# A change to a kernel

A Trainium2 kernel in Tile for eight cores. Each change is traced through the code before it is run; then its result is given, and at the end why.

## The inputs

From the reference program:

~~~python
kernel_name = 'mk_decoder_preln_d1_seqx_r8_3c7f6a'
~~~

The reference program's inputs, by name, type and shape, before any split over the cores:

~~~text
x: bfloat16 [64, 128, 128]
ctx_1024: bfloat16 [64, 77, 128]
L0_attn_Wq: bfloat16 [128, 128]
L0_attn_bq: bfloat16 [128]
L0_attn_Wk: bfloat16 [128, 128]
L0_attn_bk: bfloat16 [128]
L0_attn_Wv: bfloat16 [128, 128]
L0_attn_bv: bfloat16 [128]
L0_attn_Wo: bfloat16 [128, 128]
L0_attn_bo: bfloat16 [128]
L0_xattn_Wq: bfloat16 [16, 128, 8]
L0_xattn_bq: bfloat16 [16, 8]
L0_xattn_Wk: bfloat16 [16, 128, 8]
L0_xattn_bk: bfloat16 [16, 8]
L0_xattn_Wv: bfloat16 [16, 128, 8]
L0_xattn_bv: bfloat16 [16, 8]
L0_xattn_Wo: bfloat16 [128, 128]
L0_xattn_bo: bfloat16 [128]
L0_ffn_router_w: bfloat16 [128, 8]
L0_ffn_up_w: bfloat16 [7, 128, 512]
L0_ffn_gate_w: bfloat16 [7, 128, 512]
L0_ffn_down_w: bfloat16 [7, 512, 128]
L0_ffn_shared_up_w: bfloat16 [128, 512]
L0_ffn_shared_gate_w: bfloat16 [128, 512]
L0_ffn_shared_down_w: bfloat16 [512, 128]
~~~

## The kernel

This version passes the check below.

~~~python
import numpy as np
import ml_dtypes
import concourse.bass as bass
from concourse import mybir
from concourse.libnrt import get_dma_mask_from_physical, logical_to_physical_core_id, PhysicalAddress
BF = mybir.dt.bfloat16
F32 = mybir.dt.float32
ACT = mybir.ActivationFunctionType
OP = mybir.AluOpType
AX = mybir.AxisListType
PSUM = bass.MemoryType.PSUM
ALL = ("core_a", "core_b", "hbm")
NB, S, D, H, DH, T = 8, 128, 128, 16, 8, 77
NE, HID = 8, 512
SCALE = DH ** -0.5
def input_shard_spec():
    return {"x": (ALL, None, None), "ctx_1024": (ALL, None, None)}
def _consts():
    p = np.arange(128)
    d = p % 8
    ident = np.eye(128, dtype=np.float32)
    rot_t = np.zeros((128, 128), np.float32)
    for e in range(128):
        if e % 8 < 4:
            rot_t[e + 4, e] = -1.0
        else:
            rot_t[e - 4, e] = 1.0
    ones_m = np.zeros((128, 4, 32), np.float32)
    for j in range(4):
        ones_m[:, j, 8 * j:8 * j + 8] = 1.0
    ones_row = np.ones((128, 256), np.float32)
    cb = np.concatenate([ident, rot_t, ones_m.reshape(128, 128), ones_row], 1).astype(ml_dtypes.bfloat16)
    inv = 1.0 / 10000.0 ** ((d % 4).astype(np.float32) / 4.0)
    ang = inv[:, None].astype(np.float32) * np.arange(128, dtype=np.float32)[None, :]
    hm = np.stack([(p % 32) // 8 == j for j in range(4)], 1).astype(np.float32)
    cf = np.concatenate([np.cos(ang), np.sin(ang), hm], 1).astype(np.float32)
    return cb, cf
def kernel(tc, ins, outs):
    nc = tc.nc
    out = outs[0]
    cb_np, cf_np = _consts()
    cb_d = nc.inline_tensor(cb_np, name="cst_b")
    cf_d = nc.inline_tensor(cf_np, name="cst_f")
    from contextlib import ExitStack
    with ExitStack() as es:
        cp = es.enter_context(tc.tile_pool(name="const", bufs=1))
        wk = es.enter_context(tc.tile_pool(name="work", bufs=2))
        x_sb = cp.tile([128, NB, D], BF, name="x_sb")
        xr = ins["x"][:, :, :].rearrange("b s d -> s b d")
        cb = cp.tile([128, 640], BF, name="cb")
        cf = cp.tile([128, 260], F32, name="cf")
        wq = cp.tile([128, 4, 128], BF, name="wq")
        brow = cp.tile([1, 8, 128], BF, name="brow")
        ctx_sb = cp.tile([T, NB, D], BF, name="ctx_sb")
        xw = cp.tile([128, 4, 128], BF, name="xw")
        rw = cp.tile([128, NE], BF, name="rw")
        upw = cp.tile([128, NE, HID], BF, name="upw")
        gtw = cp.tile([128, NE, HID], BF, name="gtw")
        dnw = cp.tile([128, NE, 4, D], BF, name="dnw")
        def row(eng, i, ap):
            eng.dma_start(brow[:, i], ap.rearrange("(o d) -> o d", o=1))
        nc.sync.dma_start(x_sb[:, 0:2], xr[:, 0:2])
        nc.scalar.dma_start(cb[:], cb_d[:, :])
        nc.sync.dma_start(wq[:, 0], ins["L0_attn_Wq"][:, :])
        nc.sync.dma_start(wq[:, 1], ins["L0_attn_Wk"][:, :])
        row(nc.gpsimd, 0, ins["L0_attn_bq"][:])
        row(nc.gpsimd, 1, ins["L0_attn_bk"][:])
        nc.scalar.dma_start(cf[:], cf_d[:, :])
        nc.sync.dma_start(x_sb[:, 2:8], xr[:, 2:8])
        nc.sync.dma_start(wq[:, 2], ins["L0_attn_Wv"][:, :])
        nc.sync.dma_start(wq[:, 3], ins["L0_attn_Wo"][:, :])
        nc.scalar.preload_act_table_set("natural_log_exp_and_others")
        row(nc.sync, 2, ins["L0_attn_bv"][:])
        row(nc.sync, 3, ins["L0_attn_bo"][:])
        nc.sync.dma_start(ctx_sb[:], ins["ctx_1024"][:, :, :].rearrange("b s d -> s b d"))
        for i, n in enumerate(["Wk", "Wv", "Wq"]):
            nc.gpsimd.dma_start(xw[:, (i + 1) % 3].rearrange("d (h k) -> d h k", h=H), ins["L0_xattn_" + n][:, :, :].rearrange("h d k -> d h k"))
        for i, n in enumerate(["bq", "bk", "bv"]):
            row(nc.sync, 4 + i, ins["L0_xattn_" + n][:, :].rearrange("h k -> (h k)"))
        row(nc.sync, 7, ins["L0_xattn_bo"][:])
        nc.sync.dma_start(xw[:, 3], ins["L0_xattn_Wo"][:, :])
        nc.sync.dma_start(rw[:], ins["L0_ffn_router_w"][:, :])
        nc.sync.dma_start(gtw[:, 7], ins["L0_ffn_shared_gate_w"][:, :])
        nc.sync.dma_start(upw[:, 7], ins["L0_ffn_shared_up_w"][:, :])
        nc.sync.dma_start(dnw[:, 7], ins["L0_ffn_shared_down_w"][:, :].rearrange("(c h) d -> h c d", h=128))
        nc.sync.dma_start(gtw[:, 0:7], ins["L0_ffn_gate_w"][:, :, :].rearrange("e d h -> d e h"))
        nc.sync.dma_start(upw[:, 0:7], ins["L0_ffn_up_w"][:, :, :].rearrange("e d h -> d e h"))
        for e in range(7):
            nc.sync.dma_start(dnw[:, e], ins["L0_ffn_down_w"][e, :, :].rearrange("(c h) d -> h c d", h=128))
        ident, rot2, ones_r = cb[:, 0:128], cb[:, 0:256], cb[:, 384:512]
        rot_t = cb[:, 128:256]
        csT, hm = cf[:, 0:256].rearrange("p (z s) -> p z s", z=2), cf[:, 256:260]
        ones256 = cb[0:1, 384:640]
        wT = cp.tile([128, 6, 128], BF, name="wT")
        bcol = cp.tile([128, 8], F32, name="bcol")
        bcb = cp.tile([128, 6], BF, name="bcb")
        crow = cp.tile([1, 2, 128], BF, name="crow")
        rrow = cp.tile([1, 2, 128], BF, name="rrow")
        x1 = cp.tile([128, NB, D], F32, name="x1")
        x2 = cp.tile([128, NB, D], F32, name="x2")
        yT = cp.tile([128, 3, NB * S], BF, name="yT")
        vm = cp.tile([128, NB, H, 9], BF, name="vm")
        kT = cp.tile([128, NB * S], BF, name="kT")
        qbd = cp.tile([128, 2, 4, NB * S], BF, name="qbd")
        ctxT = cp.tile([128, NB * T], BF, name="ctxT")
        kxT = cp.tile([128, NB * T], BF, name="kxT")
        vx = cp.tile([T, NB, H, 9], BF, name="vx")
        eps = cp.tile([128, 1], F32, name="eps")
        nc.vector.memset(eps[:], 1e-5)
        nc.vector.memset(vm[:, :, :, 8:9], 1.0)
        nc.vector.memset(vx[:, :, :, 8:9], 1.0)
        stage = cp.tile([128, 8, NB * D], BF, name="stage")
        with tc.tile_pool(name="pt", bufs=2, space=PSUM) as pt, tc.tile_pool(name="spool", bufs=2, space=PSUM) as spool, \
                tc.tile_pool(name="opool", bufs=1, space=PSUM) as opool, tc.tile_pool(name="fpool", bufs=1, space=PSUM) as fpool, tc.tile_pool(name="ppool", bufs=4) as ppool:
            one11 = cb[0:1, 384:385]
            def bias_cols(ps, lo, idx):
                for i, bi in enumerate(idx):
                    nc.tensor.matmul(ps[:, lo + i:lo + i + 1], brow[:, bi], one11, start=True, stop=True)
            def wprep_qk():
                wps = pt.tile([128, 512], F32, name="wps", tag="pt")
                nc.tensor.matmul(wps[:, 0:256], wq[:, 0], rot2, start=True, stop=True)
                nc.vector.tensor_copy(wT[:, 0:2].rearrange("p a b -> p (a b)"), wps[:, 0:256])
                nc.tensor.matmul(wps[:, 256:512], wq[:, 1], rot2, start=True, stop=True)
                nc.scalar.copy(wT[:, 2:4].rearrange("p a b -> p (a b)"), wps[:, 256:512])
                bps = pt.tile([128, 512], F32, name="bps", tag="pt")
                bias_cols(bps, 0, [0, 1])
                nc.vector.tensor_copy(bcb[:, 0:2], bps[:, 0:2])
                for w in range(2):
                    nc.tensor.matmul(bps[0:1, 128 + 128 * w:256 + 128 * w], bcb[:, w:w + 1], rot_t, start=True, stop=True)
                nc.vector.tensor_copy(rrow[:].rearrange("p a b -> p (a b)"), bps[0:1, 128:384])
            def wprep_vo():
                wps = pt.tile([128, 512], F32, name="wps2", tag="pt")
                nc.tensor.matmul(wps[:, 0:128], wq[:, 2], ident, start=True, stop=True)
                nc.tensor.matmul(wps[:, 128:256], wq[:, 3], ident, start=True, stop=True)
                nc.scalar.copy(wT[:, 4:6].rearrange("p a b -> p (a b)"), wps[:, 0:256])
            def wprep_x():
                bps = pt.tile([128, 512], F32, name="bps2", tag="pt")
                bias_cols(bps, 0, [4, 5, 2, 6])
                nc.vector.tensor_copy(bcol[:, 4:6], bps[:, 0:2])
                nc.vector.tensor_copy(bcb[:, 4:6], bps[:, 2:4])
                nc.tensor.matmul(bps[0:1, 128:256], bcb[:, 4:5], wT[:, 5], start=True, stop=True)
                nc.tensor.matmul(bps[0:1, 256:384], bcb[:, 5:6], xw[:, 3], start=True, stop=True)
                nc.vector.tensor_tensor(crow[:, 0], bps[0:1, 128:256], brow[:, 3], op=OP.add)
                nc.vector.tensor_tensor(crow[:, 1], bps[0:1, 256:384], brow[:, 7], op=OP.add)
            def layernorm(src, p, ph, y=None):
                mv = wk.tile([128, 2, 2], F32, name="mv", bufs=4)
                st = wk.tile([128, 2, 6], F32, name="st", bufs=4)
                for i in range(2):
                    nc.vector.bn_stats(st[:, i], src[:, 2 * p + i])
                    nc.vector.bn_aggr(mv[:, i], st[:, i])
                lv = wk.tile([128, 2], F32, name="lv", bufs=4)
                nc.scalar.activation(lv[:], mv[:, :, 1], ACT.Ln, bias=eps[:])
                rstd = wk.tile([128, 2], F32, name="rstd", bufs=4)
                nc.scalar.activation(rstd[:], lv[:], ACT.Exp, scale=-0.5)
                if y is None:
                    y = wk.tile([128, 2, D], BF, name="y", bufs=3)
                for i in range(2):
                    nc.vector.tensor_scalar(y[:, i], src[:, 2 * p + i], mv[:, i, 0:1], rstd[:, i:i + 1], op0=OP.subtract, op1=OP.mult)
                tp = pt.tile([128, 512], BF, name="tp", tag="pt")
                for i in range(2):
                    nc.tensor.transpose(tp[:, i * 128:(i + 1) * 128], y[:, i], ident)
                nc.vector.tensor_copy(yT[:, ph, p * 256:(p + 1) * 256], tp[:, 0:256])
                return y
            def masks(ph, p, qr, npool):
                for j in range(4):
                    qo = qbd[:, ph, j, p * 256:(p + 1) * 256]
                    if j < npool:
                        nc.gpsimd.tensor_scalar(qo, qr[:], hm[:, j:j + 1], 1.0, op0=OP.mult, op1=OP.mult)
                    else:
                        nc.vector.tensor_scalar(qo, qr[:], hm[:, j:j + 1], None, op0=OP.mult)
            def prep(p):
                layernorm(x_sb, p, 0)
                ps = slice(p * 256, (p + 1) * 256)
                for w in range(2):
                    qp = pt.tile([128, 2, 256], F32, name="qp", tag="pt")
                    tt = wk.tile([128, 2, 256], BF, name="tt", bufs=4)
                    for z in range(2):
                        nc.tensor.matmul(qp[:, z], (brow if z == 0 else rrow)[:, w], ones256, start=True, stop=False)
                        nc.tensor.matmul(qp[:, z], wT[:, 2 * w + z], yT[:, 0, ps], start=False, stop=True)
                    nc.vector.tensor_tensor(tt[:].rearrange("p z (b s) -> p z b s", b=2), qp[:].rearrange("p z (b s) -> p z b s", b=2),
                                            csT.unsqueeze(2).to_broadcast([128, 2, 2, 128]), op=OP.mult)
                    if w == 0:
                        qr = wk.tile([128, 256], BF, name="qr", bufs=3)
                        nc.vector.tensor_tensor(qr[:], tt[:, 0], tt[:, 1], op=OP.add)
                        masks(0, p, qr, 0 if p == 0 else 1)
                    else:
                        nc.vector.tensor_tensor(kT[:, ps], tt[:, 0], tt[:, 1], op=OP.add)
            def prep_v(p):
                vp = pt.tile([128, 2, 128], F32, name="vp", tag="pt")
                for i in range(2):
                    nc.tensor.matmul(vp[:, i], yT[:, 0, (2 * p + i) * 128:(2 * p + i + 1) * 128], wT[:, 4], start=True, stop=True)
                nc.vector.tensor_copy(vm[:, 2 * p:2 * p + 2, :, 0:8].rearrange("p b h d -> p (b h) d"), vp[:].rearrange("p b (h d) -> p (b h) d", h=H))
            def xprep(p):
                layernorm(x1, p, 1)
                qp = pt.tile([128, 256], F32, name="xqp", tag="pt")
                nc.tensor.matmul(qp[:], xw[:, 0], yT[:, 1, p * 256:(p + 1) * 256], start=True, stop=True)
                qr = wk.tile([128, 256], BF, name="qr", bufs=3)
                nc.vector.tensor_scalar(qr[:], qp[:], bcol[:, 4:5], None, op0=OP.add)
                masks(1, p, qr, 1 if p == 0 else 4)
            def ctx_prep(g):
                tp = pt.tile([128, 512], BF, name="tp", tag="pt")
                for i in range(4):
                    nc.tensor.transpose(tp[:, i * 80:i * 80 + T], ctx_sb[:, g * 4 + i], ident[0:T, 0:T])
                nc.vector.tensor_copy(ctxT[:, g * 4 * T:(g + 1) * 4 * T].rearrange("p (b t) -> p b t", b=4), tp[:, 0:320].rearrange("p (b t) -> p b t", b=4)[:, :, 0:T])
                n4 = 4 * T
                kp = pt.tile([128, 512], F32, name="kp", tag="pt")
                nc.tensor.matmul(kp[:, 0:n4], xw[:, 1], ctxT[:, g * n4:(g + 1) * n4], start=True, stop=True)
                nc.vector.tensor_scalar(kxT[:, g * n4:(g + 1) * n4], kp[:, 0:n4], bcol[:, 5:6], None, op0=OP.add)
                vp = pt.tile([128, 4, 128], F32, name="vxp", tag="pt")
                for i in range(4):
                    b = g * 4 + i
                    nc.tensor.matmul(vp[0:T, i], ctxT[:, b * T:(b + 1) * T], xw[:, 2], start=True, stop=True)
                nc.vector.tensor_copy(vx[:, g * 4:(g + 1) * 4, :, 0:8].rearrange("p b h d -> p (b h) d"), vp[0:T].rearrange("p b (h d) -> p (b h) d", h=H))
            cfg = [(kT, vm, 128, 5, x_sb, x1), (kxT, vx, T, 3, x1, x2)]
            ols = {}
            def core(p, ph):
                kt, vt, nk = cfg[ph][:3]
                ol = opool.tile([128, 2, H, 9], F32, name="ol")
                ols[p, ph] = ol
                for bi in range(2):
                    b = 2 * p + bi
                    pb = ppool.tile([128, H, 128], BF, name="pb")
                    for hf in range(2):
                        sp = spool.tile([128, 2, 4, 128], F32, name="sp")
                        for gg in range(2):
                            g = 2 * hf + gg
                            nc.tensor.matmul(sp[0:nk, gg], kt[32 * g:32 * g + 32, b * nk:(b + 1) * nk],
                                             qbd[32 * g:32 * g + 32, ph, :, b * 128:(b + 1) * 128], start=True, stop=True)
                        pq = pb[0:nk, 8 * hf:8 * hf + 8]
                        nc.scalar.activation(pq.rearrange("p h q -> p (h q)"), sp[0:nk].rearrange("p a h q -> p (a h q)"), ACT.Exp, scale=SCALE)
                        if ph == 0:
                            nc.gpsimd.affine_select(pq, pq, pattern=[[0, 8], [1, 128]], compare_op=OP.is_ge, fill=0.0, base=0, channel_multiplier=-1)
                    for h in range(H):
                        nc.tensor.matmul(ol[:, bi, h], pb[0:nk, h], vt[:, b, h], start=True, stop=True)
            def fin_att(p, ph):
                ol = ols[p, ph]
                wo = wT[:, 5] if ph == 0 else xw[:, 3]
                res, dst = cfg[ph][4:]
                rl = wk.tile([128, 2, H], F32, name="rl", bufs=3)
                nc.vector.reciprocal(rl[:], ol[:, :, :, 8])
                on = wk.tile([128, 2, H, 8], BF, name="on", bufs=3)
                nc.vector.tensor_tensor(on[:], ol[:, :, :, 0:8], rl[:].unsqueeze(3).to_broadcast([128, 2, H, 8]), op=OP.mult)
                fp = fpool.tile([128, 512], F32, name="fp")
                tp = fp[:, 0:128].bitcast(BF)
                yp = fp[:, 128:384].rearrange("p (b d) -> p b d", b=2)
                for bi in range(2):
                    nc.tensor.transpose(tp[:, bi * 128:(bi + 1) * 128], on[:, bi].rearrange("p h d -> p (h d)"), ident)
                oT = wk.tile([128, 256], BF, name="oT", bufs=3)
                nc.vector.tensor_copy(oT[:], tp[:, 0:256])
                for bi in range(2):
                    nc.tensor.matmul(yp[:, bi], oT[:, bi * 128:(bi + 1) * 128], wo, start=True, stop=False)
                    nc.tensor.matmul(yp[:, bi], ones_r[0:1, :], crow[:, ph], start=False, stop=True)
                nc.vector.tensor_tensor(dst[:, 2 * p:2 * p + 2], yp, res[:, 2 * p:2 * p + 2], op=OP.add)
            wprep_qk()
            prep(0)
            wprep_vo()
            prep_v(0)
            prep(1)
            prep_v(1)
            core(0, 0)
            prep(2)
            wprep_x()
            fin_att(0, 0)
            prep_v(2)
            core(1, 0)
            prep(3)
            fin_att(1, 0)
            prep_v(3)
            xprep(0)
            core(2, 0)
            ctx_prep(0)
            fin_att(2, 0)
            xprep(1)
            core(3, 0)
            core(0, 1)
            ctx_prep(1)
            fin_att(3, 0)
            xprep(2)
            fin_att(0, 1)
            core(1, 1)
            xprep(3)
            fin_att(1, 1)
            core(2, 1)
            fin_att(2, 1)
            core(3, 1)
            fin_att(3, 1)
            yx = cp.tile([128, NE, NB * S], BF, name="yx")
            nc.gpsimd.memset(stage[:].rearrange("p r f -> p (r f)").bitcast(F32), 0.0)
            for g in range(2):
                y = wk.tile([128, 4, D], BF, name="y4")
                layernorm(x2, 2 * g, 2, y[:, 0:2])
                layernorm(x2, 2 * g + 1, 2, y[:, 2:4])
                gs = slice(g * 512, (g + 1) * 512)
                lp = pt.tile([128, 4, NE], F32, name="lp", tag="pt")
                for i in range(4):
                    b = g * 4 + i
                    nc.tensor.matmul(lp[:, i], yT[:, 2, b * 128:(b + 1) * 128], rw[:], start=True, stop=True)
                mx = wk.tile([128, 4], F32, name="mx")
                nc.vector.tensor_reduce(mx[:], lp[:], axis=AX.X, op=OP.max)
                lm = wk.tile([128, 4, NE], F32, name="lm")
                nc.vector.tensor_tensor(lm[:], lp[:], mx[:].unsqueeze(2).to_broadcast([128, 4, NE]), op=OP.subtract)
                ex = wk.tile([128, 4, NE], F32, name="ex")
                nc.scalar.activation(ex[:], lm[:], ACT.Exp)
                sm = wk.tile([128, 4], F32, name="sm")
                nc.vector.tensor_reduce(sm[:], ex[:], axis=AX.X, op=OP.add)
                pr = wk.tile([128, 4], F32, name="pr")
                nc.vector.reciprocal(pr[:], sm[:])
                oh = wk.tile([128, 4, NE], F32, name="oh")
                nc.vector.tensor_single_scalar(oh[:], lm[:], 0.0, op=OP.is_ge)
                mk = wk.tile([128, 4, NE], F32, name="mk")
                nc.vector.tensor_tensor(mk[:], oh[:], pr[:].unsqueeze(2).to_broadcast([128, 4, NE]), op=OP.mult)
                for e in range(7):
                    ys = wk.tile([128, 4, D], BF, name="ys")
                    for i in range(4):
                        nc.gpsimd.tensor_scalar(ys[:, i], y[:, i], mk[:, i, e:e + 1], 2.0, op0=OP.mult, op1=OP.mult)
                    tp = pt.tile([128, 512], BF, name="tp", tag="pt")
                    for i in range(4):
                        nc.tensor.transpose(tp[:, i * 128:(i + 1) * 128], ys[:, i], ident)
                    nc.vector.tensor_copy(yx[:, e, gs], tp[:])
        fin = cp.tile([128, NB, D], BF, name="fin")
        with tc.tile_pool(name="pg", bufs=2, space=PSUM) as pg, tc.tile_pool(name="pa", bufs=1, space=PSUM) as pa, tc.tile_pool(name="hp", bufs=6) as hp:
            for g in range(2):
                gs = slice(g * 512, (g + 1) * 512)
                acc = pa.tile([128, 4, 128], F32, name=f"acc{g}")
                order = [7, 0, 1, 2, 3, 4, 5, 6]
                for n, e in enumerate(order):
                    hs = []
                    for c in range(4):
                        gp = pg.tile([128, 512], F32, name="gp")
                        up = pg.tile([128, 512], F32, name="up")
                        nc.tensor.matmul(gp[:], gtw[:, e, c * 128:(c + 1) * 128], yT[:, 2, gs], start=True, stop=True)
                        nc.tensor.matmul(up[:], upw[:, e, c * 128:(c + 1) * 128], (yT[:, 2] if e == 7 else yx[:, e])[:, gs], start=True, stop=True)
                        sg = hp.tile([128, 512], BF, name="sg")
                        nc.scalar.activation(sg[:], gp[:], ACT.Silu)
                        hd = hp.tile([128, 512], BF, name="hd")
                        nc.vector.tensor_tensor(hd[:], up[:], sg[:], op=OP.mult)
                        hs.append(hd)
                    for i in range(4):
                        for c in range(4):
                            nc.tensor.matmul(acc[:, i], hs[c][:, i * 128:(i + 1) * 128], dnw[:, e, c], start=(n == 0 and c == 0 and i == 0), stop=(n == 7 and c == 3), skip_group_check=True)
                nc.vector.tensor_tensor(fin[:, g * 4:(g + 1) * 4], acc[:], x2[:, g * 4:(g + 1) * 4], op=OP.add)
        with tc.collective(replica_groups=[list(range(8))], shared_outs=[stage[:]], sems=1) as cc:
            (recv,) = cc.sems
            for arm in tc.SwitchCoreId([mybir.EngineType.Pool], n=128):
                rank = arm.logical % 8
                base = arm.logical - rank
                tgt = logical_to_physical_core_id(base, arm.node_id_4)
                if rank == 0:
                    tot = 0
                    for r in range(1, 8):
                        src = logical_to_physical_core_id(base + r, arm.node_id_4)
                        tot += bin(get_dma_mask_from_physical(src, tgt)).count("1")
                    cc.wait_entry_barrier(synchronizes=[stage[:]])
                    cc.wait_inc(recv, tot, acquire=[stage[:]])
                else:
                    ta = PhysicalAddress.from_phys(tgt)
                    cc.remote_dma(stage[:, rank], fin[:].rearrange("p b d -> p (b d)"), remote_sem=recv, pid=ta.pnc, routing_id=ta.rid,
                                  dma_engine_mask=get_dma_mask_from_physical(int(arm) % 128, tgt))
        ov = out[:, :, :].rearrange("(r b) s d -> s r b d", r=8)
        nc.sync.dma_start(ov[:, 0], fin[:])
        nc.sync.dma_start(ov[:, 1:8], stage[:, 1:8].rearrange("p r (b d) -> p r b d", b=NB))
~~~

## The check

Each version is built for the chip and then run in the instruction-level simulator with its race detector on. The run must end, and the outputs must be finite and agree with the reference within bounds. A version can fail by a data race, a semaphore race, a deadlock, NaN or inf, wrong values, a read of memory that it has not written, or a refusal by the build. The simulator fills memory that was never written with NaN and refuses most reads of bytes that still belong to an earlier tile. Tile gives a tile its slot at its first write; tiles of one tag take their slots in the order in which the code first writes them, while other ready work may be reordered; a deadlock over slots is found when the kernel is built.

## Change 1, to the kernel above

~~~diff
--- before.py
+++ after.py
@@ -90,12 +90,14 @@
         ident, rot2, ones_r = cb[:, 0:128], cb[:, 0:256], cb[:, 384:512]
         rot_t = cb[:, 128:256]
         csT, hm = cf[:, 0:256].rearrange("p (z s) -> p z s", z=2), cf[:, 256:260]
-        ones256 = cb[0:1, 384:640]
+        ones256 = cb[:, 384:640]
         wT = cp.tile([128, 6, 128], BF, name="wT")
         bcol = cp.tile([128, 8], F32, name="bcol")
         bcb = cp.tile([128, 6], BF, name="bcb")
-        crow = cp.tile([1, 2, 128], BF, name="crow")
-        rrow = cp.tile([1, 2, 128], BF, name="rrow")
+        crow = cp.tile([128, 2, 128], BF, name="crow")
+        rrow = cp.tile([128, 4, 128], BF, name="rrow")
+        nc.gpsimd.memset(crow[:], 0.0)
+        nc.gpsimd.memset(rrow[:], 0.0)
         x1 = cp.tile([128, NB, D], F32, name="x1")
         x2 = cp.tile([128, NB, D], F32, name="x2")
         yT = cp.tile([128, 3, NB * S], BF, name="yT")
@@ -111,7 +113,7 @@
         nc.vector.memset(vx[:, :, :, 8:9], 1.0)
         stage = cp.tile([128, 8, NB * D], BF, name="stage")
         with tc.tile_pool(name="pt", bufs=2, space=PSUM) as pt, tc.tile_pool(name="spool", bufs=2, space=PSUM) as spool, \
-                tc.tile_pool(name="opool", bufs=1, space=PSUM) as opool, tc.tile_pool(name="fpool", bufs=1, space=PSUM) as fpool, tc.tile_pool(name="ppool", bufs=4) as ppool:
+                tc.tile_pool(name="opool", bufs=1, space=PSUM) as opool, tc.tile_pool(name="fpool", bufs=1, space=PSUM) as fpool, tc.tile_pool(name="ppool", bufs=8) as ppool:
             one11 = cb[0:1, 384:385]
             def bias_cols(ps, lo, idx):
                 for i, bi in enumerate(idx):
@@ -127,7 +129,8 @@
                 nc.vector.tensor_copy(bcb[:, 0:2], bps[:, 0:2])
                 for w in range(2):
                     nc.tensor.matmul(bps[0:1, 128 + 128 * w:256 + 128 * w], bcb[:, w:w + 1], rot_t, start=True, stop=True)
-                nc.vector.tensor_copy(rrow[:].rearrange("p a b -> p (a b)"), bps[0:1, 128:384])
+                nc.vector.tensor_copy(rrow[0:1, 0:2].rearrange("p a b -> p (a b)"), bps[0:1, 128:384])
+                nc.vector.tensor_copy(rrow[0:1, 2:4].rearrange("p a b -> p (a b)"), brow[:, 0:2].rearrange("p a b -> p (a b)"))
             def wprep_vo():
                 wps = pt.tile([128, 512], F32, name="wps2", tag="pt")
                 nc.tensor.matmul(wps[:, 0:128], wq[:, 2], ident, start=True, stop=True)
@@ -140,8 +143,8 @@
                 nc.vector.tensor_copy(bcb[:, 4:6], bps[:, 2:4])
                 nc.tensor.matmul(bps[0:1, 128:256], bcb[:, 4:5], wT[:, 5], start=True, stop=True)
                 nc.tensor.matmul(bps[0:1, 256:384], bcb[:, 5:6], xw[:, 3], start=True, stop=True)
-                nc.vector.tensor_tensor(crow[:, 0], bps[0:1, 128:256], brow[:, 3], op=OP.add)
-                nc.vector.tensor_tensor(crow[:, 1], bps[0:1, 256:384], brow[:, 7], op=OP.add)
+                nc.vector.tensor_tensor(crow[0:1, 0], bps[0:1, 128:256], brow[:, 3], op=OP.add)
+                nc.vector.tensor_tensor(crow[0:1, 1], bps[0:1, 256:384], brow[:, 7], op=OP.add)
             def layernorm(src, p, ph, y=None):
                 mv = wk.tile([128, 2, 2], F32, name="mv", bufs=4)
                 st = wk.tile([128, 2, 6], F32, name="st", bufs=4)
@@ -175,14 +178,14 @@
                     qp = pt.tile([128, 2, 256], F32, name="qp", tag="pt")
                     tt = wk.tile([128, 2, 256], BF, name="tt", bufs=4)
                     for z in range(2):
-                        nc.tensor.matmul(qp[:, z], (brow if z == 0 else rrow)[:, w], ones256, start=True, stop=False)
+                        nc.tensor.matmul(qp[:, z], rrow[:, w if z else 2 + w], ones256, start=True, stop=False)
                         nc.tensor.matmul(qp[:, z], wT[:, 2 * w + z], yT[:, 0, ps], start=False, stop=True)
                     nc.vector.tensor_tensor(tt[:].rearrange("p z (b s) -> p z b s", b=2), qp[:].rearrange("p z (b s) -> p z b s", b=2),
                                             csT.unsqueeze(2).to_broadcast([128, 2, 2, 128]), op=OP.mult)
                     if w == 0:
                         qr = wk.tile([128, 256], BF, name="qr", bufs=3)
                         nc.vector.tensor_tensor(qr[:], tt[:, 0], tt[:, 1], op=OP.add)
-                        masks(0, p, qr, 0 if p == 0 else 1)
+                        masks(0, p, qr, 0)
                     else:
                         nc.vector.tensor_tensor(kT[:, ps], tt[:, 0], tt[:, 1], op=OP.add)
             def prep_v(p):
@@ -196,7 +199,7 @@
                 nc.tensor.matmul(qp[:], xw[:, 0], yT[:, 1, p * 256:(p + 1) * 256], start=True, stop=True)
                 qr = wk.tile([128, 256], BF, name="qr", bufs=3)
                 nc.vector.tensor_scalar(qr[:], qp[:], bcol[:, 4:5], None, op0=OP.add)
-                masks(1, p, qr, 1 if p == 0 else 4)
+                masks(1, p, qr, 0 if p == 0 else 2)
             def ctx_prep(g):
                 tp = pt.tile([128, 512], BF, name="tp", tag="pt")
                 for i in range(4):
@@ -212,11 +215,9 @@
                     nc.tensor.matmul(vp[0:T, i], ctxT[:, b * T:(b + 1) * T], xw[:, 2], start=True, stop=True)
                 nc.vector.tensor_copy(vx[:, g * 4:(g + 1) * 4, :, 0:8].rearrange("p b h d -> p (b h) d"), vp[0:T].rearrange("p b (h d) -> p (b h) d", h=H))
             cfg = [(kT, vm, 128, 5, x_sb, x1), (kxT, vx, T, 3, x1, x2)]
-            ols = {}
+            pbs = {}
             def core(p, ph):
                 kt, vt, nk = cfg[ph][:3]
-                ol = opool.tile([128, 2, H, 9], F32, name="ol")
-                ols[p, ph] = ol
                 for bi in range(2):
                     b = 2 * p + bi
                     pb = ppool.tile([128, H, 128], BF, name="pb")
@@ -230,10 +231,15 @@
                         nc.scalar.activation(pq.rearrange("p h q -> p (h q)"), sp[0:nk].rearrange("p a h q -> p (a h q)"), ACT.Exp, scale=SCALE)
                         if ph == 0:
                             nc.gpsimd.affine_select(pq, pq, pattern=[[0, 8], [1, 128]], compare_op=OP.is_ge, fill=0.0, base=0, channel_multiplier=-1)
+                    pbs[b, ph] = pb
+            def fin_att(p, ph):
+                vt, nk = cfg[ph][1:3]
+                ol = opool.tile([128, 2, H, 9], F32, name="ol")
+                for bi in range(2):
+                    b = 2 * p + bi
+                    pb = pbs.pop((b, ph))
                     for h in range(H):
                         nc.tensor.matmul(ol[:, bi, h], pb[0:nk, h], vt[:, b, h], start=True, stop=True)
-            def fin_att(p, ph):
-                ol = ols[p, ph]
                 wo = wT[:, 5] if ph == 0 else xw[:, 3]
                 res, dst = cfg[ph][4:]
                 rl = wk.tile([128, 2, H], F32, name="rl", bufs=3)
@@ -249,40 +255,40 @@
                 nc.vector.tensor_copy(oT[:], tp[:, 0:256])
                 for bi in range(2):
                     nc.tensor.matmul(yp[:, bi], oT[:, bi * 128:(bi + 1) * 128], wo, start=True, stop=False)
-                    nc.tensor.matmul(yp[:, bi], ones_r[0:1, :], crow[:, ph], start=False, stop=True)
+                    nc.tensor.matmul(yp[:, bi], ones_r, crow[:, ph], start=False, stop=True)
                 nc.vector.tensor_tensor(dst[:, 2 * p:2 * p + 2], yp, res[:, 2 * p:2 * p + 2], op=OP.add)
             wprep_qk()
             prep(0)
+            core(0, 0)
             wprep_vo()
             prep_v(0)
             prep(1)
             prep_v(1)
-            core(0, 0)
+            core(1, 0)
             prep(2)
             wprep_x()
             fin_att(0, 0)
             prep_v(2)
-            core(1, 0)
+            core(2, 0)
             prep(3)
             fin_att(1, 0)
             prep_v(3)
+            core(3, 0)
             xprep(0)
-            core(2, 0)
             ctx_prep(0)
+            core(0, 1)
             fin_att(2, 0)
             xprep(1)
-            core(3, 0)
-            core(0, 1)
+            core(1, 1)
             ctx_prep(1)
             fin_att(3, 0)
             xprep(2)
             fin_att(0, 1)
-            core(1, 1)
+            core(2, 1)
             xprep(3)
             fin_att(1, 1)
-            core(2, 1)
+            core(3, 1)
             fin_att(2, 1)
-            core(3, 1)
             fin_att(3, 1)
             yx = cp.tile([128, NE, NB * S], BF, name="yx")
             nc.gpsimd.memset(stage[:].rearrange("p r f -> p (r f)").bitcast(F32), 0.0)
~~~

### Trace

1. Hunks, in the diff's order.
   - `ones256` becomes `cb[:, 384:640]`. `crow` grows to [128,2,128] and `rrow` to [128,4,128], with a Pool memset on each.
   - `ppool` goes from 4 to 8 bufs.
   - `wprep_qk` writes `rrow[0:1, 0:2]` and adds a copy of `brow[:, 0:2]` into `rrow[0:1, 2:4]`.
   - `wprep_x` writes `crow[0:1, ...]`.
   - `prep` takes both biases from `rrow`. `masks` gets new `npool` values (0; 0 or 2).
   - `ol` and its matmuls move from `core` to `fin_att`; the dict `ols` becomes `pbs`.
   - The closing matmul of `fin_att` uses the full `ones_r` and `crow[:, ph]`.
   - The calls to `core` are issued earlier.

2. Does `cb[:, 384:640]` hold ones on all partitions? `cb_np` concatenates 128 + 128 + 128 + 256 columns, so 384:640 is `ones_row = np.ones((128, 256))`, every row 1. `nc.scalar.dma_start(cb[:], cb_d[:, :])` writes all 128 rows. `one11 = cb[0:1, 384:385]` is untouched.

3. Are the widened biases arithmetically the same? `matmul(qp[:, z], rrow[:, w if z else 2 + w], ones256)` has stationary [128,128] and moving [128,256], with K=128. Output (e, s) is the sum over p of rrow[p, ., e]·1. Rows 1..127 come only from `memset(rrow[:], 0.0)`, so the sum is row 0's value. No unwritten row enters, hence no 0·NaN.

4. Are the indices right? Before, z=0 took `brow[:, w]` and z=1 took `rrow[:, w]`. Now z=0, w=0 gives slot 2, a copy of `brow` 0; z=0, w=1 gives slot 3, `brow` 1; z=1 gives slots 0 and 1, the rotated biases from `bps[0:1, 128:384]`. Copy shapes are [1,256] to [1,256] in bf16. The two `row(nc.gpsimd, ...)` loads fill `brow` 0 and 1 earlier in the code.

5. Could the memset land after the row-0 writes? The memsets are on Pool and the copies on VectorE, overlapping on partition 0. They are traced before `wprep_qk`, and Tile orders write-after-write on a tile by semaphore. The same holds for `crow`: memset, then the two adds in `wprep_x`, then the PE reads. SBUF memsets are legal on Pool.

6. `ones_r` is [128,128] and `crow[:, ph]` is [128,128]. The product puts crow row 0 on each of 128 output rows, plus zeros. Output `yp[:, bi]` is [128,128] as before. `crow[0:1, 0]` is [1,128], matching `bps[0:1, 128:256]` and `brow[:, 3]`.

7. Accumulation in `qp`: 2·256·4 = 2048 B, one bank. A `start` for z=1 clears the bank's written bits (the Trainium skill's PSUM page), so it must not slip between z=0's two matmuls. The code writes z=0 start, z=0 add, z=1 start, z=1 add. The Trainium skill says matmuls start and complete in program order, and Tile gives two TensorE instructions on one bank queue order. The sequence therefore stands, with the same flags and addresses. In `yp` the order is likewise bi=0 complete, then bi=1.

8. PSUM space: `pt` 2 banks, `spool` 4096 B = 2 banks × 2 = 4, `opool` 1, `fpool` 1; 8 in all, with no new tile.

9. SBUF: the const tiles add to about 113 KB. `ppool` is 8 · 16·128·2 = 32 KiB, the work tiles roughly 15–20 KB. About 165 KB is far from 208 KiB. `hp` opens after `ppool` closes.

10. Does holding `pb` until `fin_att` deadlock over 8 slots? Live `pb` counts by call: core(0,0) 2; core(1,0) 4; fin(0,0) 2; core(2,0) 4; fin(1,0) 2; core(3,0) 4; core(0,1) 6; fin(2,0) 4; core(1,1) 6; fin(3,0) 4; fin(0,1) 2; core(2,1) 4; fin(1,1) 2; core(3,1) 4; fin(2,1) 2; fin(3,1) 0. The peak of 6 fits in 8. The order of tag `pt` is unchanged, since neither `core` nor `fin_att` uses it.

11. `pbs[b, ph] = pb` is set once per `bi`, after both `hf` halves. For (3,1) the keys are (6,1) and (7,1), popped by `fin_att(3, 1)`. `cfg[ph][1:3]` gives (vm, 128) or (vx, T). No other line reads `ols`.

12. Do the earlier `core` calls read bytes already traced as written?
    - core(0,0) needs `kT[0:256]` and `qbd` of pair 0, both from prep(0); `vm` is not read there.
    - fin_att(0,0) follows prep_v(0), wprep_vo (`wT` 5) and wprep_x (`crow`).
    - core(3,0) follows prep(3); fin_att(2,0) follows prep_v(2), and fin_att(3,0) follows prep_v(3).
    - core(0,1) follows xprep(0) and ctx_prep(0). core(1,1) follows xprep(1), whose `x1[2:4]` is from fin_att(1,0); its b=2,3 lie in group 0 of `kxT`.
    - core(2,1) has b=4,5, after ctx_prep(1) and xprep(2), whose `x1[4:6]` is from fin_att(2,0).
    - core(3,1) follows xprep(3), after fin_att(3,0).
    - `bcol` 4:6, used by xprep and ctx_prep, comes from wprep_x. Every read is covered.

13. `ol` has one slot. Each `fin_att` writes it, then reads it on VectorE through `rl` and `on`; the next call's first write waits for that release. Its matmuls have `start=True, stop=True`, with nothing accumulated. `pb[0:nk, h]` reads only rows 0..76 for phase 1, exactly those the Exp writes.

14. Masks: with `npool` 0 all four j run on VectorE; with 2, j=0,1 run on Pool. Both forms write bf16 SBUF from `qr` and `hm`, and Pool touches no PSUM. All four `qbd` slots are written either way.

15. Score matmuls with K=32 at different row tiles could share a bank: `sp[0:nk, gg]` is 2048 B per gg, so each gg has its own bank, and these lines are unedited. The widened K=128 bias matmuls write alongside K=128 main matmuls in one bank, with no differing row tiles.

16. Weighing: no fault followed from any step. The riskiest new access is the K=128 read of `rrow` and `crow`, closed by `nc.gpsimd.memset(crow[:], 0.0)` and `nc.gpsimd.memset(rrow[:], 0.0)`; next is `pb` lifetime, closed by `bufs=8` against a peak of 6. The forecast is that the version should pass.

Verdict before the run: it passes the check (chance of passing: 93 in 100).

### Result

The version passed the check.

## Why change 1 passed

A near version read memory that it had not written, or went out of bounds:

~~~text
concourse.bass_interp.WorkerFailure: Worker process crashed during simulation: 1 (exit code 1), 2 (exit code 1), 3 (exit code 1), 4 (exit code 1), 5 (exit code 1), 6 (exit code 1), 7 (exit code 1), 8 (exit code 1)
Worker 1 raised RuntimeError: Attempt to read data for sbuf tensor vm_156 (id: 25) accessed memory that's partially uninitialized
(The other workers' errors are in this exception's `raised`, and on stderr.)
~~~

From that version to this one:

~~~diff
--- before.py
+++ after.py
@@ -114,5 +114,5 @@
         stage = cp.tile([128, 8, NB * D], BF, name="stage")
         with tc.tile_pool(name="pt", bufs=2, space=PSUM) as pt, tc.tile_pool(name="spool", bufs=2, space=PSUM) as spool, \
-                tc.tile_pool(name="opool", bufs=1, space=PSUM) as opool, tc.tile_pool(name="fpool", bufs=1, space=PSUM) as fpool, tc.tile_pool(name="ppool", bufs=4) as ppool:
+                tc.tile_pool(name="opool", bufs=1, space=PSUM) as opool, tc.tile_pool(name="fpool", bufs=1, space=PSUM) as fpool, tc.tile_pool(name="ppool", bufs=8) as ppool:
             one11 = cb[0:1, 384:385]
             def bias_cols(ps, lo, idx):
@@ -216,9 +216,7 @@
                 nc.vector.tensor_copy(vx[:, g * 4:(g + 1) * 4, :, 0:8].rearrange("p b h d -> p (b h) d"), vp[0:T].rearrange("p b (h d) -> p (b h) d", h=H))
             cfg = [(kT, vm, 128, 5, x_sb, x1), (kxT, vx, T, 3, x1, x2)]
-            ols = {}
+            pbs = {}
             def core(p, ph):
                 kt, vt, nk = cfg[ph][:3]
-                ol = opool.tile([128, 2, H, 9], F32, name="ol")
-                ols[p, ph] = ol
                 for bi in range(2):
                     b = 2 * p + bi
@@ -234,8 +232,13 @@
                         if ph == 0:
                             nc.gpsimd.affine_select(pq, pq, pattern=[[0, 8], [1, 128]], compare_op=OP.is_ge, fill=0.0, base=0, channel_multiplier=-1)
+                    pbs[b, ph] = pb
+            def fin_att(p, ph):
+                vt, nk = cfg[ph][1:3]
+                ol = opool.tile([128, 2, H, 9], F32, name="ol")
+                for bi in range(2):
+                    b = 2 * p + bi
+                    pb = pbs.pop((b, ph))
                     for h in range(H):
                         nc.tensor.matmul(ol[:, bi, h], pb[0:nk, h], vt[:, b, h], start=True, stop=True)
-            def fin_att(p, ph):
-                ol = ols[p, ph]
                 wo = wT[:, 5] if ph == 0 else xw[:, 3]
                 res, dst = cfg[ph][4:]
~~~

The easiest break is the earlier attention call. The new order runs `prep(0)`, `core(0, 0)`, `wprep_vo()`, `prep_v(0)`. Before `prep_v(0)`, the traced code has written only column 8 of `vm`, by `nc.vector.memset(vm[:, :, :, 8:9], 1.0)`; columns 0:8 of batches 0 and 1 come from the copy in `prep_v(0)`.

In this version `core(0, 0)` reads `kT`, `qbd` and its own `sp` and `pb`, and not `vm`. The product `nc.tensor.matmul(ol[:, bi, h], pb[0:nk, h], vt[:, b, h], ...)` stands in `fin_att`, and `fin_att(0, 0)` follows `prep_v(0)`.

The near version has the same early calls but keeps that matmul inside `core`. Its message, `sbuf tensor vm_156` "partially uninitialized", fits column 8 written and 0:8 not. The message names the tensor only; but that matmul is the only reader of `vm`, and every other `core(p, 0)` call follows its `prep_v(p)`, so the reading matmul is the one in `core(0, 0)`. A read is made to wait only for writes traced before it, so nothing makes this one wait for `prep_v(0)`, and the rule broken is the check's: no read of unwritten bytes. The kernel before the change was protected by placing `prep_v(0)` before `core(0, 0)`.

The move also makes `pb` live until `fin_att`: at most 6 tiles, after `core(0, 1)` and `core(1, 1)`, within `bufs=8`. Moving the matmul with 4 slots is not run.

The trace in hindsight. Step 12 decided it: "`vm` is not read there", with `fin_att(0,0)` placed after `prep_v(0)`. Reading `vm` there is the fault of the near version. Step 10's count recounts to a peak of 6 against 8 slots, and its sequence holds. Step 8's 8 banks and step 9's roughly 113 KB of constants recount as well. Step 16 names the `rrow` and `crow` read as riskiest; the near diff leaves those lines alone, and its failure lay in `vm`. The pass settles the simulator's view of the zeroed rows and the slot lifetime; it settles nothing about the chip.

To carry over. When a call is moved earlier in a Tile kernel, list every tile its body reads and find each one's writer above the new position; when a consumer moves later to allow this, recount the live tiles against the pool's `bufs`.
